# A change to a kernel

A Trainium2 kernel in raw Bass. Each change is traced through the code before it is run; then its result is given, and at the end why.

## The inputs

From the reference program:

~~~python
kernel_name = 'mk_hybrid_d2_jaxref_r8_a70ec0'
~~~

The reference program's inputs, by name, type and shape:

~~~text
L0_attn_a_hidden_states: float32 [8, 256, 256]
L0_attn_a_Wq: float32 [256, 256]
L0_attn_a_Wk: float32 [256, 256]
L0_attn_a_Wv: float32 [256, 256]
L0_attn_a_Wo: float32 [256, 256]
L0_attn_b_Wq: float32 [256, 256]
L0_attn_b_bq: float32 [256]
L0_attn_b_Wk: float32 [256, 256]
L0_attn_b_bk: float32 [256]
L0_attn_b_Wv: float32 [256, 256]
L0_attn_b_bv: float32 [256]
L0_attn_b_Wo: float32 [256, 256]
L0_attn_b_bo: float32 [256]
L0_ffn_weight: float32 [256, 256]
L0_ffn_scale_weight: float32 [256]
L0_ffn_bias: float32 [256]
L1_attn_a_qkv_w: float32 [768, 256]
L1_attn_a_qkv_norm_w: float32 [256]
L1_attn_a_proj_w: float32 [256, 256]
L1_attn_a_proj_norm_w: float32 [256]
L1_attn_a_norm_w: float32 [256]
L1_attn_a_s: float32 [16]
L1_attn_b_Wq: float32 [256, 256]
L1_attn_b_Wk: float32 [256, 256]
L1_attn_b_Wv: float32 [256, 256]
L1_attn_b_Wo: float32 [256, 256]
L1_attn_b_bo: float32 [256]
L1_attn_b_lq1: float32 [8]
L1_attn_b_lq2: float32 [8]
L1_attn_b_lk1: float32 [8]
L1_attn_b_lk2: float32 [8]
L1_ffn_W1: float32 [1024, 256]
L1_ffn_W2: float32 [256, 1024]
L1_ffn_W3: float32 [1024, 256]
~~~

## The kernel

This version passes the check below. Parts that the changes do not touch are left out, as marked.

~~~python
from contextlib import ExitStack
import concourse.bass as bass
from concourse import mybir
F32 = mybir.dt.float32
F32R = mybir.dt.float32r
ALU = mybir.AluOpType
ACT = mybir.ActivationFunctionType
AX = mybir.AxisListType
P = 128
B = 8
S = 256
C = 256
CT = C // P
TT = S // P
HID = 1024
HT = HID // P
# ... lines 17 to 27 left out
    def __init__(self, name, kind, slots=0, rows=0, groups=0, depth=0, n_max=0, n_exp=0, n_out=0, scale=1.0):
        self.name, self.kind = name, kind
        self.slots, self.rows, self.groups, self.depth = slots, rows, groups, depth
        self.n_max, self.n_exp, self.n_out, self.scale = n_max, n_exp, n_out, scale
ATTN_A0 = dict(slots=2, rows=64, groups=8, depth=16, n_max=8, n_exp=8, n_out=4, scale=0.25)
RET1 = dict(slots=2, rows=64, groups=8, depth=16, n_max=0, n_exp=8, n_out=4)
ROUNDS = 8
TERMS = 48
ATTN_B0 = dict(n_max=2, n_exp=2, n_out=4, scale=0.5)
STAGES = [
    Stage("attn_a0", "narrow", **ATTN_A0),
# ... lines 39 to 41 left out
    Stage("ret1", "narrow", **RET1),
# ... lines 43 to 46 left out
def increments(st):
    n = dict(stats=TT, meanvar=TT, vareps=1, rstd=1, xn=TT, xT=1, xh=1, xl=1, y=1, xres=1)
    if st.name == "ret1":
        n.update(rstd_sq=1, ms2=1, ms2e=1, r2=1, rr=1, xh=CT)
    if st.name in ("ffn0", "attn_b0", "attn_b1"):
        n.update(xbias=1)
    if st.kind == "ffn1":
        n.update(y=0, up=HT // 2, silu=HT // 2, hid=HT // 2, hh=HT // 2, hl=HT // 2, down=HT // 2, xres=TT)
    if st.kind in ("narrow", "wide"):
        n.update(qp=1, kp=1, vp=1, qh=1, ql=1, kh=1, kl=1, vev=1)
        n.update(scoresT=st.n_exp, probs=st.n_exp, pv=st.n_exp, outT=st.n_out, out_tok=st.n_out,
                 normed=st.n_out, aT=1, ah=1, al=1)
        if st.n_max:
            n.update(scores=st.n_max, rowmax=st.n_max, maxT=1, maxh=1, maxl=1, recip=st.n_out)
# ... lines 61 to 67 stand in the diff
        n.update(qp=1, kp=1, vp=1, qev=1, kev=1, vev=1, halves=TT * 2 * len(PAIRS), prod=TT * PRODS,
                 summed=TT * PRODS, clamped=TT, smax=TT, less=TT, probs=TT, psum=TT, recip=TT, lamrec=TT, part1=TT, part2=TT, normed=TT, outT=TT,
                 clip=1, sq=1, ssq=1, ssqe=1, hpow=1, inrange=1, hr=1, hn=1, aT=1, ah=1, al=1)
    if st.name == "ret1":
        n.update(n1=1, n2=1, sq1=1, sq2=1, e1=1, e2=1, rn1=1, rn2=1)
        n.update(ah=CT)
    if st is STAGES[-1]:
        n.update(stored=16)
# ... lines 76 to 80 left out
        self.sem = {k: ctx.enter_context(nc.semaphore(f"s_{k}")) for k in names}
# ... lines 82 to 87 left out
def build(nc, T, out):
    ctx = ExitStack()
    with ctx:
        def sb(name, shape, dt=F32):
            return ctx.enter_context(nc.sbuf_tensor(name, shape, dt))
        def sem(name):
            return ctx.enter_context(nc.semaphore(name))
        sig = Signals(ctx, nc)
# ... lines 96 to 101 left out
        with nc.sbuf_tensor("below", [P, 1024], F32), nc.sbuf_tensor("w2_staged", [P, 2, HT, C], F32R) as w2_staged:
# ... lines 103 to 105 left out
        W = {}
        def weights(**sizes):
            for n, cols in sizes.items():
# ... lines 109 to 115 stand in the diff
                nc.sbuf_tensor("a0_V1", [P, TT, 16, 32], F32) as a0_V1, nc.sbuf_tensor("a0_V2", [P, TT, 16, 32], F32) as a0_V2, \
                nc.sbuf_tensor("a0_pr2", [P, 1024], F32) as a0_pr2, nc.sbuf_tensor("a0_pr3", [P, 1024], F32) as a0_pr3:
            pass
        weights(w1=HID, w3=HID)
        with nc.sbuf_tensor("a0_K2", [P, ROUNDS, S], F32R) as a0_K2, nc.sbuf_tensor("a0_V3", [P, TT, 16, 32], F32) as a0_V3, \
                nc.sbuf_tensor("a0_OS", [P, 3, S], F32) as a0_OS:
            pass
        with nc.sbuf_tensor("mask", [P, 16, S], F32) as mask:
# ... lines 124 to 150 left out
        V = sb("V", [P, TT, 16, 32])
# ... lines 152 to 156 left out
        prob_bufs = [sb(f"pr{i}", [P, TT * 512]) for i in range(2)]
        OS = sb("OS", [P, S])
        qt, kt_, vt = (scratch[:, 2048 + n * 512:2560 + n * 512].rearrange("p (t c) -> p t c", t=TT) for n in range(3))
        prods = [prob_bufs[0][:], prob_bufs[1][:], scratch[:, 0:1024], scratch[:, 1024:2048]]
# ... lines 161 to 174 left out
               for k in range(2)]
        r2t, hr0 = sb("r2t", [P, TT]), sb("hr0", [P, 32])
        absw = tmpw.rearrange("p (j n) -> p j n", j=4)
# ... lines 178 to 185 stand in the diff
        q_dram = nc.dram_tensor("q_stack", [2, 2, 2, P, S], F32, kind="Internal").ap()
        k_dram = nc.dram_tensor("k_stack", [2, 2, 2, P, S], F32, kind="Internal").ap()
        SC = [ctx.enter_context(nc.psum_tensor(f"SC{i}", [P, 1024], F32)) for i in range(2)]
# ... lines 189 to 193 left out
        negs_done, ones_done, k_ready, had_done = sem("negs_done"), sem("ones_done"), sem("k_ready"), sem("had_done")
# ... lines 195 to 205 left out
        NEEDS = {"ffn0": "f0", "attn_b0": "b0_o", "ret1": "r1_o", "ffn1": "w2", "attn_b1": "b1_o"}
# ... lines 207 to 211 left out
        def load_raw(eng, n, arrived):
            eng.dma_start(raw_view(n), T[n].rearrange("(t p) n -> p t n", p=P)).then_inc(arrived[raw_part(n)], 16)
# ... lines 214 to 238 left out
            def wait(name, k, alone=apart):
                eng.wait_ge(sig.sem[name], i * per[name] + (base[name] + k))
                if alone:
                    eng.sem_inc(passed, 1)
# ... lines 243 to 263 left out
        def due(g, offset):
            b, r = divmod(g - offset, ROUNDS)
            return [b] if r == 0 and 0 <= b < B else []
# ... lines 267 to 272 left out
            def wait(name, b, k):
                if 0 <= b < B:
                    eng.wait_ge(sig.sem[name], b * per[name] + base[name] + k)
                    if apart:
                        eng.sem_inc(passed, 1)
# ... lines 278 to 285 left out
        def _(sp):
            for b in range(B):
                sp.dma_start(x[:, b, :].rearrange("p (t c) -> p t c", t=TT),
                             T["hidden"][b].rearrange("(t p) c -> p t c", p=P)).then_inc(x_in if b else x0_in, 16)
                if b == 0:
                    for n in A0:
                        sp.dma_start(a0_raw[n], T[n].rearrange("(t p) n -> p t n", p=P)).then_inc(a0_in, 16)
                    for dst, src in ((ident[:], T["ident"]), (negs[:], T["r1_s"].rearrange("(a n) -> a n", a=1).to_broadcast([P, 16])),
                                     (diff[:], T["diff"])):
                        sp.dma_start(dst, src).then_inc(first_in, 16)
            for dst, src in ((caus[:], T["caus"]), (had_raw[:], T["had"]), (sel_raw, T["sel"])):
                sp.dma_start(dst, src).then_inc(const_in, 16)
            for dst, n in ((bq, "b0_bq"), (bk, "b0_bk"), (qkvn, "r1_qkvn"), (projn, "r1_projn")):
                sp.dma_start(dst[:], T[n]).then_inc(const_in, 16)
            for dst, n in ((bv[:], "b0_bv"), (bo0[:], "b0_bo"), (bo1[:], "b1_bo"), (bf[:], "f0_b"), (swb, "f0_s"), (nwb[:], "r1_nw")):
                sp.dma_start(dst, T[n].rearrange("(a n) -> a n", a=1).to_broadcast([P, C])).then_inc(const_in, 16)
            for j, n in enumerate(("lq1", "lk1", "lq2", "lk2")):
                sp.dma_start(lamv[:, j, :], T[n].rearrange("(a n) -> a n", a=1).to_broadcast([P, 8])).then_inc(const_in, 16)
            for n in ("f0", "b0_q", "w1"):
                load_raw(sp, n, raw_first)
            for j, n in enumerate(("r1_q", "r1_k", "r1_v", "r1_o")):
                sp.dma_start(absw[:, j, :].rearrange("p (t n) -> p t n", t=CT), T[n].rearrange("(t p) n -> p t n", p=P)).then_inc(abs_in, 16)
            sp.wait_ge(primed, 1)
            for s, st in enumerate(STAGES):
                if st.kind == "narrow":
                    stage_start(sp, s)
                    wait = waits_of(sp, s)
                    Qr, Kr = Q_rings[st.name], K_rings[st.name]
# ... lines 314 to 340 stand in the diff
                            for part in range(2):
                                r = st.rows * u + TERMS + part
                                sp.dma_start(Qr[b % len(Qr)][r:r + 1].bitcast(F32), MT[part][8 * u:8 * u + 8, :].bitcast(F32))\
                                  .then_inc(sig.sem["maxrows"], 16)
                    for g in BAND:
                        if st.name == "attn_a0":
                            for b in due(g, 9):
                                max_rows(b)
                            for b in due(g, -13):
# ... lines 350 to 367 stand in the diff
                        wait("xres", sig.per[s]["xres"])
                        sp.dma_start(out[i].rearrange("(t p) c -> p t c", p=P), x[:, i, :].rearrange("p (t c) -> p t c", t=TT))\
                          .then_inc(sig.sem["stored"], 16)
                    sp.wait_ge(sig.sem["stored"], sig.total["stored"])
        @block.gpsimd
        def _(pool):
# ... lines 374 to 410 left out
            def butterflies():
                pool.wait_ge(raw_in[raw_part("w2")], 16 * 2)
                src, dst = raw_view("w2"), tmpw.rearrange("p (t n) -> p t n", t=HT)
                for stride in (1, 2, 4):
# ... lines 415 to 418 left out
                    src, dst = dst, src
# ... lines 420 to 439 left out
            for s, st in enumerate(STAGES):
                stage_start(pool, s)
                ret = st.name == "ret1"
# ... lines 443 to 486 left out
                if st.kind == "narrow":
                    for g in BAND:
                        if ret:
                            for b in due(g, 14):
# ... lines 491 to 497 stand in the diff
                                rstd_of(b)
                                if b in (1, 3):
# ... lines 500 to 502 left out
        def evac_out(act, st, wait, prev, o):
            wait("pv", o + 1)
            if o:
                wait("out_tok", o)
            else:
                prev("out_tok")
            act.activation(OS[0:65, :], OT[o % 2][0:65, 0:S], ACT.Copy).then_inc(sig.sem["outT"], 1)
        @block.scalar
        def _(act):
# ... lines 512 to 520 left out
            def narrow(s, st):
                ret = st.name == "ret1"
                wait = waits_of(act, s)
                Vr, pr, OSr, ONr = V_rings[st.name], prob_rings[st.name], OS_rings[st.name], ON_rings[st.name]
                a = qscale[:, 0:1] if ret else 1.0
                def x_high(b):
                    wait("xT", b, 1)
                    wait("vp", b - 1, 1)
                    if ret:
# ... lines 530 to 533 left out
                def q_high(b):
                    wait("qp", b, 1)
                    wait("qstore", b - 1, 32)
                    act.activation(joined(QT[0][:]), pb[:], ACT.Copy, scale=a).then_inc(sig.sem["qh"], 1)
                def k_high(b):
                    wait("kp", b, 1)
                    wait("kstore", b - 1, 32)
# ... lines 541 to 547 stand in the diff
                       .then_inc(sig.sem["vev"], 1)
                def max_high(b):
                    wait("maxT", b, 1)
                    wait("maxrows", b - 1, 64)
                    act.activation(MT[0][0:16, :], OT[1][0:16, 0:S], ACT.Copy, scale=-1.0).then_inc(sig.sem["maxh"], 1)
                def probs(b, r):
                    wait("scoresT", b, r + 1)
                    old = b * ROUNDS + r - len(pr)
                    wait("pv", old // ROUNDS, old % ROUNDS // 2 + 1)
                    act.activation(pr[(b * ROUNDS + r) % len(pr)][:], SC[1][:], ACT.Exp, scale=st.scale).then_inc(sig.sem["probs"], 1)
                def out_high(b, o):
                    wait("pv", b, o + 1)
                    n = b * st.n_out + o
                    old = n - len(OSr)
                    wait("out_tok", old // st.n_out, old % st.n_out // 2 + 1)
                    act.activation(OSr[n % len(OSr)], OT[0][:, 0:S], ACT.Copy).then_inc(sig.sem["outT"], 1)
                def a_high(b):
                    wait("aT", b, 1)
                    wait("y", b - 1, 1)
                    if ret:
# ... lines 568 to 571 left out
                def squares(b, src, at, done):
                    for t in range(TT):
                        ins = act.activation(sq[:, t, :], src[:, t, :], ACT.Square, accum_out=ssq[:, at + t:at + t + 1])
# ... lines 575 to 584 stand in the diff
                            squares(b, ONr[b % 2], 0, "sq1")
                        for b in due(g, 17):
                            wait("n1", b, 1)
                            squares(b, ON2, TT, "sq2")
                        for b in due(g, 19):
                            wait("rn2", b, 1)
# ... lines 591 to 603 stand in the diff
                            max_high(b)
                        for b, r in running(g, 12):
                            probs(b, r)
                        for o in range(st.n_out):
# ... lines 608 to 619 left out
            for s, st in enumerate(STAGES):
# ... lines 621 to 644 left out
                def qk_high(b):
                    wait, prev = in_stage(act, s, b)
                    if st.kind == "tokens":
                        for dst, p, ps, done in ((qt, "qp", fp[1], "qev"), (kt_, "kp", fp[2], "kev")):
                            wait(p, 1)
                            if not is_first(b):
                                wait("prod", made("scores", 1) - TT * PRODS)
                            act.activation(dst.rearrange("p t c -> p (t c)"), ps, ACT.Copy).then_inc(sig.sem[done], 1)
# ... lines 653 to 655 left out
                    for parts, p, ps, h, bias in ((QT, "qp", fp[1], "qh", bq), (KT, "kp", fp[2], "kh", bk)):
                        wait(p, 1)
                        prev("scoresT")
                        if parts is QT:
                            for n in range(4):
                                t, r0 = n // 2, 64 * (n % 2)
                                act.activation(QM[0][r0:r0 + 64, n, :], ps[r0:r0 + 64, t * S:(t + 1) * S], ACT.Identity,
                                               bias=bias[r0:r0 + 64, t:t + 1]).then_inc(sig.sem[h], 1)
# ... lines 664 to 667 left out
                def v_out(b):
                    wait, prev = in_stage(act, s, b)
                    if st.kind == "tokens":
                        wait("vp", 1)
                        prev("prod")
                        act.activation(vt.rearrange("p t c -> p (t c)"), fp[3], ACT.Copy).then_inc(sig.sem["vev"], 1)
# ... lines 674 to 678 left out
                def back(i, ahead):
# ... lines 680 to 713 left out
                    if st.kind == "wide":
# ... lines 715 to 717 left out
                        for r in range(st.n_exp):
                            wait("scoresT", r + 1)
                            if r >= 2:
                                wait("pv", (r - 1) * 2)
                            else:
                                prev("pv")
                            act.activation(prob_bufs[r % 2][:], SC[r % 2][:], ACT.Exp, scale=st.scale).then_inc(sig.sem["probs"], 1)
# ... lines 725 to 738 left out
        def _(dve):
            dve.memset(ones[:], 1.0).then_inc(ones_done, 1)
            dve.memset(Vw[:, :, :, 64:65], 1.0).then_inc(ones_done, 1)
            for v in V_rings["attn_a0"]:
                dve.memset(v[:], 1.0).then_inc(ones_done, 1)
# ... lines 744 to 748 left out
            def narrow(s, st):
                ret = st.name == "ret1"
# ... lines 751 to 769 left out
                def normalise(b):
                    scale_of = rstd
                    if ret:
# ... lines 773 to 782 left out
                def x_low(b):
                    wait("xh", b, sig.per[s]["xh"])
                    if ret:
# ... lines 786 to 788 left out
                        ins.then_inc(sig.sem["xl"], 1)
                    else:
                        dve.tensor_tensor(joined(xT[1][:]), pa[:], joined(xT[0][:]).bitcast(F32), ALU.subtract).then_inc(sig.sem["xl"], 1)
                def low(b, parts, ps, high, done):
                    wait(high, b, 1)
                    dve.scalar_tensor_tensor(out=joined(parts[1][:]), in0=ps[:], scalar=a, in1=joined(parts[0][:]).bitcast(F32),
                                             op0=ALU.mult, op1=ALU.subtract).then_inc(sig.sem[done], 1)
                def maximum(b, r):
# ... lines 797 to 803 stand in the diff
                def max_low(b):
                    wait("maxh", b, 1)
                    dve.scalar_tensor_tensor(out=MT[1][0:16, :], in0=OT[1][0:16, 0:S], scalar=-1.0, in1=MT[0][0:16, :].bitcast(F32),
                                             op0=ALU.mult, op1=ALU.subtract).then_inc(sig.sem["maxl"], 1)
                def masked(b, r):
                    wait("scoresT", b, r + 1)
                    old = b * ROUNDS + r - len(pr)
                    wait("pv", old // ROUNDS, old % ROUNDS // 2 + 1)
                    heads = mask[:, r:16:8, :]
                    to, of = (q[:].rearrange("p (u k t) -> p u k t", u=2, k=TT) for q in (pr[(b * ROUNDS + r) % len(pr)], SC[r % 2]))
                    dve.tensor_tensor(to[:, :, 0, :], of[:, :, 0, :], heads, ALU.mult)
                    dve.tensor_tensor(to[:, :, 1, P:S], of[:, :, 1, P:S], heads[:, :, 0:P], ALU.mult).then_inc(sig.sem["probs"], 1)
                def heads_out(b, half):
                    ps = pa if ret and half else OT[1]
                    wait("out_tok", b, half + 1)
                    wait("aT", b - len(ONr), 1)
                    of = ps[:].rearrange("p (t h d) -> p t h d", t=TT, h=8)
                    to = ONr[b % len(ONr)][:, :, 128 * half:128 * half + 128].rearrange("p t (h d) -> p t h d", h=8)
                    if ret:
                        for t in range(TT):
                            ins = dve.tensor_scalar(to[:, t], of[:, t, :, 0:16], 0.25, None, ALU.mult)
                        ins.then_inc(sig.sem["normed"], 1)
                        return
                    dve.reciprocal(rec[:], of[:, :, :, 16]).then_inc(sig.sem["recip"], 1)
                    wait("recip", b, half + 1)
# ... lines 829 to 831 left out
                    ins.then_inc(sig.sem["normed"], 1)
# ... lines 833 to 839 left out
                def a_low(b):
                    wait("ah", b, sig.per[s]["ah"])
                    if ret:
                        for t in range(CT):
                            ins = dve.scalar_tensor_tensor(out=aT[1][:, t, :], in0=pb[:, t * S:(t + 1) * S], scalar=projn[:, t:t + 1],
                                                           in1=aT[0][:, t, :].bitcast(F32), op0=ALU.mult, op1=ALU.subtract)
                        ins.then_inc(sig.sem["al"], 1)
                    else:
                        dve.tensor_tensor(joined(aT[1][:]), pb[:], joined(aT[0][:]).bitcast(F32), ALU.subtract).then_inc(sig.sem["al"], 1)
                def residual(b):
                    wait("y", b, 1)
                    if ret:
                        ins = dve.scalar_tensor_tensor(out=x[:, b, :], in0=ps_y[:], scalar=qscale[:, 1:2], in1=x[:, b, :], op0=ALU.mult, op1=ALU.add)
                    else:
                        ins = dve.tensor_tensor(x[:, b, :], x[:, b, :], ps_y[:], ALU.add)
# ... lines 855 to 883 stand in the diff
                            max_low(b)
                        for b, r in running(g, 0):
# ... lines 886 to 896 left out
                        for b in due(g, 26):
                            a_low(b)
# ... lines 899 to 904 left out
            for s, st in enumerate(STAGES):
                stage_start(dve, s)
                ret = st.name == "ret1"
# ... lines 908 to 929 left out
                    dve.wait_ge(abs_sum, 4)
                    dve.reciprocal(qscale[:, 2:4], qscale[:, 0:2]).then_inc(q_scales, 2)
# ... lines 932 to 937 stand in the diff
                fp = front_psum(st)
                if st.name == "ffn1" and s == 5:
# ... lines 940 to 958 left out
                def x_low(b):
                    wait, prev = in_stage(dve, s, b)
                    wait("xh", 1)
                    dve.tensor_tensor(joined(xT[1][:]), fp[0], joined(xT[0][:]).bitcast(F32), ALU.subtract).then_inc(sig.sem["xl"], 1)
                def qk_low(b):
                    wait, prev = in_stage(dve, s, b)
                    wait("qh", 4)
                    for n in range(4):
                        t, r0 = n // 2, 64 * (n % 2)
# ... lines 968 to 974 left out
                def v_wide(b):
# ... lines 976 to 981 left out
                    ins.then_inc(sig.sem["vev"], 1)
# ... lines 983 to 990 left out
                def score_products(b, t):
# ... lines 992 to 998 left out
                    for u in range(SCORE_SUMS):
                        dst = buffer(b, "scores", t, u)
                        if d in PAIRS:
                            product_of(dst, d).then_inc(sig.sem["halves"], 1)
                            if pairs or t:
                                wait("prod", made("scores", t) - SCORE_SUMS + u)
# ... lines 1005 to 1007 left out
                            dve.tensor_tensor(dst, dst, tok_scores, ALU.add).then_inc(sig.sem["prod"], 1)
                            d += 2
                        else:
                            product_of(dst, d).then_inc(sig.sem["prod"], 1)
                            d += 1
                def value_products(b, t):
                    vv = vt[:, t, :].rearrange("p (h d) -> p h d", h=16)
                    for u in range(4):
                        dst = buffer(b, "values", t, u)
# ... lines 1017 to 1020 left out
                def token_softmax(b, t, between):
# ... lines 1022 to 1024 left out
                    else:
                        wait("prod", made("scores", 1))
                    wait("summed", made("scores", t))
# ... lines 1028 to 1050 left out
                    dve.tensor_tensor(tok_weights, tok_weights, tok_weights2, ALU.add).then_inc(sig.sem["normed"], 1)
                    wait("normed", t + 1)
# ... lines 1053 to 1059 left out
                def maximum(b, r):
# ... lines 1061 to 1063 left out
                    wait("scores", r + 1)
# ... lines 1065 to 1070 left out
                def heads_out(wait, prev, o):
                    wait("out_tok", o + 1)
# ... lines 1073 to 1075 left out
                    else:
                        wait("normed", o)
# ... lines 1078 to 1082 left out
                    ins.then_inc(sig.sem["normed"], 1)
                def back(i, ahead):
# ... lines 1085 to 1117 left out
                    if st.kind == "tokens":
                        ahead(0)
                        wait("vev", 1)
# ... lines 1121 to 1129 left out
                    if st.kind in ("wide", "tokens"):
                        wait("ah", 1)
                        dve.tensor_tensor(joined(aT[1][:]), pa[:], joined(aT[0][:]).bitcast(F32), ALU.subtract).then_inc(sig.sem["al"], 1)
# ... lines 1133 to 1154 left out
        def _(pe):
            def narrow(s, st, turn, channels_out, tokens_out, w):
                ret = st.name == "ret1"
                wait = waits_of(pe, s)
                wq, wk, wv, wo = w
                Qr, Kr, Vr, pr, OSr, ONr = (ring[st.name] for ring in (Q_rings, K_rings, V_rings, prob_rings, OS_rings, ON_rings))
# ... lines 1161 to 1190 stand in the diff
                            ins = pe.matmul(SC[0][:, 512 * u + S * (g % 2):512 * u + S * (g % 2) + S], Qr[b % len(Qr)][rows, g, t * P:(t + 1) * P],
                                            Kr[b % len(Kr)][rows, g, :], start=True, stop=True)
                    ins.then_inc(sig.sem["scores"], 1)
                def max_turned(b):
                    wait("rowmax", b, ROUNDS)
                    wait("normed", b - 2, TT)
                    m0 = 16 * (b % 2)
                    for t in range(TT):
                        ins = pe.transpose(OT[1][0:16, t * P:(t + 1) * P], mx[:, t, m0:m0 + 16], ident[:])
# ... lines 1200 to 1208 stand in the diff
                        if r == 0:
                            wait("maxrows", b, 64)
                        before = b * ROUNDS + r - 1
                        to, depth = SC[1], TERMS + 2
                    wait("probs", before // ROUNDS, before % ROUNDS + 1)
                    for kt in range(TT):
                        t0 = P * kt if ret else 0
                        for u in range(2):
                            rows, c = slice(64 * u, 64 * u + depth), 512 * u + S * kt
                            ins = pe.matmul(to[:, c + t0:c + S], Kr[b % len(Kr)][rows, r, kt * P:(kt + 1) * P], Qr[b % len(Qr)][rows, r, t0:S],
                                            start=True, stop=True)
                    ins.then_inc(sig.sem["scoresT"], 1)
                def attend(b, o):
                    if o == 0:
                        wait("vev", b, 1)
                        wait("outT", b - 1, st.n_out)
# ... lines 1225 to 1227 left out
                    for kt in range(TT):
                        t0 = P * kt if ret else 0
                        for n in range(4):
                            r, u = 2 * o + n // 2, n % 2
                            p = pr[(b * ROUNDS + r) % len(pr)][:].rearrange("p (u k t) -> p u k t", u=2, k=TT)
                            ins = pe.matmul(OT[0][32 * n:32 * n + 32, t0:S], Vr[b % len(Vr)][:, kt, 2 * r + u, :], p[:, u, kt, t0:S],
                                            start=kt == 0, stop=kt == 1, tile_position=(0, 32 * n), skip_group_check=True)
                    ins.then_inc(sig.sem["pv"], 1)
                def to_tokens(b, half):
                    ps = pa if ret and half else OT[1]
                    wait("outT", b, 2 * half + 2)
# ... lines 1239 to 1244 stand in the diff
                        wait("xres", b - 3, 1)
                        wait("normed", b - 1, 1)
                    else:
                        wait("maxl", b + 1, 1)
                        wait("normed", b - 1, TT)
                    for o in (2 * half, 2 * half + 1):
                        for t in range(TT):
                            c = S * t + P * (o % 2)
                            ins = pe.transpose(ps[:, c:c + P], OSr[(b * st.n_out + o) % len(OSr)][:, t * P:(t + 1) * P], ident[:])
# ... lines 1254 to 1260 stand in the diff
                    wait("al", b, 1)
                    wait("xres", b - 1, 1)
                    if ret:
                        wait("normed", b + 1, 1)
                        wait("normed", b + 2, 1)
                    else:
                        wait("kl", b + 5, 1)
                    tokens_out(OT[1] if ret else pa, aT, wo, "y")
                for g in BAND:
                    if ret:
# ... lines 1271 to 1293 stand in the diff
                            max_turned(b)
                        for b, r in running(g, 0):
                            scores(b, r)
                        for b, r in running(g, 12):
                            scores_t(b, r)
                        for o in range(st.n_out):
# ... lines 1300 to 1319 left out
            pe.wait_ge(ones_done, 2 + len(V_rings["attn_a0"]))
            for s, st in enumerate(STAGES):
# ... lines 1322 to 1365 left out
                def qk(b):
                    wait, prev = in_stage(pe, s, b)
                    if pre:
                        wait("xl", 1)
# ... lines 1370 to 1376 left out
                def sums(b, kind, t):
                    wait, prev = in_stage(pe, s, b)
                    terms, width, ps = (SCORE_SUMS, 512, SC[t]) if kind == "scores" else (4, C, OT[t])
                    for n in range(terms):
                        m = made(kind, t) - terms + n
                        wait("prod", m + 1)
                        for c in range(0, 1024, width):
                            dst = ps[:, c:c + width] if kind == "scores" else ps[:, 0:C]
# ... lines 1385 to 1388 left out
                def scores(b, r):
# ... lines 1390 to 1392 left out
                    for n in range(4):
                        dst, t = SC[r % 2][:, n * S:(n + 1) * S], r
                        ins = three(pe, dst, [q[:, n, t * P:(t + 1) * P] for q in QM], [q[:, n // 2, :] for q in KT], True, True)
                    ins.then_inc(sig.sem["scores"], 1)
                def scores_t(b, r):
# ... lines 1398 to 1400 left out
                    for kt in range(TT):
                        dst = SC[r % 2][:, kt * 512:(kt + 1) * 512]
# ... lines 1403 to 1407 left out
                    ins.then_inc(sig.sem["scoresT"], 1)
                def early(b):
                    wait, prev = in_stage(pe, s, b)
                    wait("kl", CT)
                    wait("vev", 1)
                    for r in range(EARLY):
                        scores(b, r)
                def back(i, ahead):
                    wait, prev = in_stage(pe, s, i)
                    if st.kind == "ffn0":
                        wait("xl", 1)
# ... lines 1419 to 1421 left out
                    if st.kind == "ffn1":
# ... lines 1423 to 1440 left out
                        wait("xl", 1)
# ... lines 1442 to 1448 left out
                    if st.kind == "tokens":
# ... lines 1450 to 1459 left out
                        wait("al", 1)
                        tokens_out(pb, aT, W["b1_o"], "y")
                    if st.kind == "wide":
                        wait("rowmax", st.n_max)
# ... lines 1464 to 1468 left out
                        def attend(r):
                            wait("probs", r + 1)
                            p = prob_bufs[r % 2][:].rearrange("p (k h t) -> p k h t", k=TT, h=2)
                            for u in range(2):
# ... lines 1473 to 1477 left out
                                ins.then_inc(sig.sem["pv"], 1)
                        def to_tokens(o):
                            wait("outT", o + 1)
                            if o >= 2:
                                wait("normed", o - 1)
                            for t in range(TT):
                                ins = pe.transpose((pb, pa)[o % 2][:, t * 65:(t + 1) * 65], OS[0:65, t * P:(t + 1) * P], ident[0:65, 0:65])
                            ins.then_inc(sig.sem["out_tok"], 1)
# ... lines 1486 to 1497 left out
                        wait("normed", st.n_out)
                        turn(ON, pa, "aT")
                        ahead(3)
                        wait("al", 1)
# ... lines 1502 to 1519 left out
def _layouts(inputs):
    import numpy as np
    a = {k: np.asarray(inputs[v]) for k, v in _WEIGHTS.items()}
    half, d, j = np.meshgrid(np.arange(2), np.arange(16), np.arange(8), indexing="ij")
    qk16 = ((half * 8 + j) * 16 + d).ravel()
    d, half, j = np.meshgrid(np.arange(8), np.arange(2), np.arange(16), indexing="ij")
    qk8 = (j * 16 + 2 * d + half).ravel()
    g, half, d = np.meshgrid(np.arange(8), np.arange(2), np.arange(16), indexing="ij")
# ... lines 1528 to 1564 left out
~~~

## The check

Each version is built for the chip and then run in the instruction-level simulator with its race detector on. The run must end, and the outputs must be finite and agree with the reference within bounds. A version can fail by a data race, a semaphore race, a deadlock, NaN or inf, wrong values, a read of memory that it has not written, or a refusal by the build. The simulator fills memory that was never written with NaN and refuses most reads of bytes that still belong to an earlier tile. The race detector takes semaphore waits and drains, with what follows from them, as order. Queue order serves between TensorE's matmuls and transposes, except in the row-tile case below; on another engine it does not order a compute instruction's write after an earlier compute instruction's read, whatever the distance. It also counts as data races, when nothing orders them, two engines on one PSUM bank and 32-partition quadrant, reads included; two matmuls from different row tiles of one tiling mode into one bank and quadrant; and two Pool instructions in which different Q7 cores both read or both write the same 16 partitions, the cores being counted from each operand's start partition. A wait on an engine's compute instruction covers its earlier compute instructions. Most reads of SBUF or PSUM bytes last written under another tensor's name are refused, padding included.

## Change 1, to the kernel above

~~~diff
--- before.py
+++ after.py
@@ -61,7 +61,8 @@
     if st.kind == "wide":
         n.update(qh=4, ql=4, kh=CT, kl=CT, pv=4)
     if st.kind == "narrow":
-        n.update(pv=st.n_out, out_tok=TT, normed=TT, qstore=32, kstore=32, qload=32 * st.slots, kload=32 * st.slots)
+        n.update(pv=st.n_out, out_tok=TT, normed=TT, qstore=32, kstore=32, qload=32 * st.slots, kload=32 * st.slots,
+                 qload2=32 * st.slots, kload2=32 * st.slots)
         if st.n_max:
             n.update(recip=TT, maxrows=32 * st.slots)
     if st.kind == "tokens":
@@ -109,7 +110,7 @@
                 W[n] = (sb(f"{n}_h", [P, CT, cols], F32R), sb(f"{n}_l", [P, CT, cols], F32R))
         weights(a0_q=C, a0_k=C, a0_v=C, a0_o=C)
         with nc.sbuf_tensor("r1_K1", [P, ROUNDS, S], F32R) as r1_K1, nc.sbuf_tensor("r1_V1", [P, TT, 16, 32], F32) as r1_V1, \
-                nc.sbuf_tensor("r1_pr2", [P, 1024], F32) as r1_pr2, nc.sbuf_tensor("r1_pr3", [P, 1024], F32) as r1_pr3:
+                nc.sbuf_tensor("r1_pr2", [P, 1024], F32) as r1_pr2, nc.sbuf_tensor("r1_V2", [P, TT, 16, 32], F32) as r1_V2:
             pass
         weights(f0=C, b0_q=C, b0_k=C, b0_v=C, b0_o=C)
         with nc.sbuf_tensor("a0_Q2", [P, ROUNDS, S], F32R) as a0_Q2, nc.sbuf_tensor("a0_K1", [P, ROUNDS, S], F32R) as a0_K1, \
@@ -178,8 +179,8 @@
         Q_rings = {"attn_a0": [Qs[:, n * 2048:(n + 1) * 2048].rearrange("p (g t) -> p g t", g=ROUNDS) for n in range(2)] + [a0_Q2[:]]}
         Q_rings["ret1"] = Q_rings["attn_a0"][0:2]
         K_rings = {"attn_a0": [Ks, a0_K1, a0_K2], "ret1": [Ks, r1_K1]}
-        V_rings = {"attn_a0": [V, a0_V1, a0_V2, a0_V3], "ret1": [V, r1_V1]}
-        prob_rings = {"attn_a0": prob_bufs + [a0_pr2, a0_pr3], "ret1": prob_bufs + [r1_pr2, r1_pr3]}
+        V_rings = {"attn_a0": [V, a0_V1, a0_V2, a0_V3], "ret1": [V, r1_V1, r1_V2]}
+        prob_rings = {"attn_a0": prob_bufs + [a0_pr2, a0_pr3], "ret1": prob_bufs + [r1_pr2]}
         OS_rings = {"attn_a0": [OS[:]] + [a0_OS[:, n, :] for n in range(3)],
                     "ret1": [OS[:]] + [scratch[:, 512 + n * S:768 + n * S] for n in range(2)]}
         ON_rings = {"attn_a0": [ON[:]], "ret1": [ON[:], scratch[:, 0:512].rearrange("p (t c) -> p t c", t=TT)]}
@@ -314,27 +315,31 @@
                     def store(b, low, stored, loaded, parts, dram):
                         wait(low, b, 1)
                         wait(loaded, b - 2, 64)
+                        wait(loaded + "2", b - 2, 64)
                         for term in range(2):
                             sp.dma_start(dram[b % 2, :, term].rearrange("u p t -> p u t"), parts[term][:].bitcast(F32))\
                               .then_inc(sig.sem[stored], 16)
-                    def fetch(dst, rows, src, arrived):
-                        sp.dma_start(dst[rows].bitcast(F32), src).then_inc(sig.sem[arrived], 16)
-                    def load_q(b):
-                        wait("scoresT", b - len(Qr), ROUNDS)
+                    def fetch(ring, b, rows, half, src, arrived):
+                        sp.dma_start(ring[b % len(ring)][rows, 4 * half:4 * half + 4, :].bitcast(F32), src[:, 4 * half:4 * half + 4, :])\
+                          .then_inc(sig.sem[arrived], 16)
+                    def load_q(b, half):
+                        wait("scoresT", b - len(Qr), 4 * half + 4)
                         wait("qstore", b, 32)
+                        arrived = ("qload", "qload2")[half]
                         for u in range(st.slots):
                             r0 = st.rows * u
-                            fetch(Qr[b % len(Qr)], slice(r0, r0 + 32), q_dram[b % 2, u].rearrange("t (d j) n -> (t d) j n", j=ROUNDS), "qload")
-                            fetch(Qr[b % len(Qr)], slice(r0 + 32, r0 + 48), q_dram[b % 2, u, 0].rearrange("(d j) n -> d j n", j=ROUNDS), "qload")
-                    def load_k(b):
+                            fetch(Qr, b, slice(r0, r0 + 32), half, q_dram[b % 2, u].rearrange("t (d j) n -> (t d) j n", j=ROUNDS), arrived)
+                            fetch(Qr, b, slice(r0 + 32, r0 + 48), half, q_dram[b % 2, u, 0].rearrange("(d j) n -> d j n", j=ROUNDS), arrived)
+                    def load_k(b, half):
                         if s == 0 and b == 0:
                             sp.wait_ge(k_ready, 2 * len(Kr))
-                        wait("scoresT", b - len(Kr), ROUNDS)
+                        wait("scoresT", b - len(Kr), 4 * half + 4)
                         wait("kstore", b, 32)
+                        arrived = ("kload", "kload2")[half]
                         for u in range(st.slots):
                             r0 = st.rows * u
-                            fetch(Kr[b % len(Kr)], slice(r0, r0 + 16), k_dram[b % 2, u, 0].rearrange("(d j) n -> d j n", j=ROUNDS), "kload")
-                            fetch(Kr[b % len(Kr)], slice(r0 + 16, r0 + 48), k_dram[b % 2, u].rearrange("t (d j) n -> (t d) j n", j=ROUNDS), "kload")
+                            fetch(Kr, b, slice(r0, r0 + 16), half, k_dram[b % 2, u, 0].rearrange("(d j) n -> d j n", j=ROUNDS), arrived)
+                            fetch(Kr, b, slice(r0 + 16, r0 + 48), half, k_dram[b % 2, u].rearrange("t (d j) n -> (t d) j n", j=ROUNDS), arrived)
                     def max_rows(b):
                         wait("maxl", b, 1)
                         for u in range(st.slots):
@@ -350,18 +355,21 @@
                                 store(b, "kl", "kstore", "kload", KT, k_dram)
                             for b in due(g, -11):
                                 store(b, "ql", "qstore", "qload", QT, q_dram)
-                            for b in due(g, -5):
-                                load_q(b)
-                            for b in due(g, -4):
-                                load_k(b)
+                            for half in range(2):
+                                for b in due(g, 4 * half - 8):
+                                    load_q(b, half)
+                                for b in due(g, 4 * half - 6):
+                                    load_k(b, half)
                         else:
-                            for b in due(g, -7):
+                            for b in due(g, -12):
                                 store(b, "ql", "qstore", "qload", QT, q_dram)
-                            for b in due(g, -5):
+                            for b in due(g, -10):
                                 store(b, "kl", "kstore", "kload", KT, k_dram)
-                                load_q(b)
-                            for b in due(g, -4):
-                                load_k(b)
+                            for half in range(2):
+                                for b in due(g, 3 * half - 9):
+                                    load_q(b, half)
+                                for b in due(g, 3 * half - 8):
+                                    load_k(b, half)
                 if s == len(STAGES) - 1:
                     for i in range(B):
                         wait, prev = in_stage(sp, s, i)
@@ -491,7 +499,7 @@
                                 norm_scale(b, "sq1", "e1", "rn1", 1e-6, 0)
                             for b in due(g, 17):
                                 norm_scale(b, "sq2", "e2", "rn2", F32_EPS, TT)
-                            for b in due(g, -13):
+                            for b in due(g, -20):
                                 rstd_of(b)
                         else:
                             for b in due(g, -22):
@@ -541,7 +549,7 @@
                     act.activation(joined(KT[0][:]), pa[:], ACT.Copy, scale=a).then_inc(sig.sem["kh"], 1)
                 def v_out(b):
                     if b == 0:
-                        act.wait_ge(ones_done, 2 + len(V_rings["attn_a0"]) + (1 if ret else 0))
+                        act.wait_ge(ones_done, 2 + len(V_rings["attn_a0"]) + (2 if ret else 0))
                     wait("vp", b, 1)
                     wait("pv", b - len(Vr), st.n_out)
                     act.activation(Vr[b % len(Vr)][:, :, :, 0:16], pb[:].rearrange("p (t h d) -> p t h d", t=TT, h=16), ACT.Copy, scale=a)\
@@ -575,10 +583,10 @@
                     ins.then_inc(sig.sem[done], 1)
                 for g in BAND:
                     if ret:
-                        for b in due(g, -4):
+                        for b in due(g, -8):
                             v_out(b)
                         for o in range(st.n_out):
-                            for b in due(g, 4 + 2 * o):
+                            for b in due(g, 3 + 2 * o):
                                 out_high(b, o)
                         for b in due(g, 14):
                             wait("normed", b, TT)
@@ -591,13 +599,13 @@
                             for t in range(TT):
                                 ins = act.activation(ONr[b % 2][:, t, :], ON2[:, t, :], ACT.Copy, scale=hr[:, TT + t:TT + t + 1])
                             ins.then_inc(sig.sem["n2"], 1)
-                        for b in due(g, 22):
+                        for b in due(g, 26):
                             a_high(b)
-                        for b in due(g, -10):
+                        for b in due(g, -15):
                             x_high(b)
-                        for b in due(g, -8):
+                        for b in due(g, -13):
                             q_high(b)
-                        for b in due(g, -6):
+                        for b in due(g, -11):
                             k_high(b)
                     else:
                         for b in due(g, 8):
@@ -797,7 +805,7 @@
                     if r == 0:
                         wait("maxT", b - 2, 1)
                     wait("scores", b, r + 1)
-                    t, k = divmod(r, 4)
+                    k, t = divmod(r, 2)
                     m0 = 16 * (b % 2)
                     dve.tensor_reduce(mx[:, t, m0:m0 + 16].rearrange("p (u g) -> p u g", u=2)[:, :, 2 * k:2 * k + 2],
                                       SC[0][:].rearrange("p (u g k) -> p u g k", u=2, g=2), AX.X, ALU.max).then_inc(sig.sem["rowmax"], 1)
@@ -855,29 +863,29 @@
                     ins.then_inc(sig.sem["xres"], 1)
                 for g in BAND:
                     if ret:
+                        for b in due(g, 26):
+                            a_low(b)
                         for b, r in running(g, 0):
                             masked(b, r)
-                        for b in due(g, -9):
+                        for b in due(g, -15):
                             x_low(b)
-                        for b in due(g, -7):
+                        for b in due(g, -12):
                             low(b, QT, pb, "qh", "ql")
-                        for b in due(g, -5):
+                        for b in due(g, -10):
                             low(b, KT, pa, "kh", "kl")
-                        for b in due(g, 9):
+                        for b in due(g, 10):
                             heads_out(b, 0)
                         for b in due(g, 13):
                             heads_out(b, 1)
                         for b in due(g, 16):
                             first_norm(b)
-                        for b in due(g, 22):
-                            a_low(b)
-                        for b in due(g, 28):
+                        for b in due(g, 31):
                             residual(b)
-                        for b in due(g, -14):
+                        for b in due(g, -21):
                             stats(b)
-                        for b in due(g, -13):
+                        for b in due(g, -20):
                             mean_square(b)
-                        for b in due(g, -11):
+                        for b in due(g, -18):
                             normalise(b)
                     else:
                         for b in due(g, 9):
@@ -932,6 +940,7 @@
                 if ret:
                     dve.wait_ge(mask_done, 1)
                     dve.memset(r1_V1[:], 1.0).then_inc(ones_done, 1)
+                    dve.memset(r1_V2[:], 1.0).then_inc(ones_done, 1)
                 if st.kind == "narrow":
                     narrow(s, st)
                     continue
@@ -1161,30 +1170,33 @@
                 def x_turned(b):
                     wait("xn", b, TT)
                     wait("kl", b - 1, 1)
-                    if ret:
-                        wait("normed", b - 3, TT)
-                    else:
+                    if not ret:
                         wait("xres", b - 6, 1)
                     turn(xn, pa, "xT")
                 def q_out(b):
                     wait("xl", b, 1)
                     wait("vev", b - 1, 1)
-                    wait("al", b - (4 if ret else 5), 1)
+                    wait("al", b - 5, 1)
                     channels_out(pb, wq, "qp")
                 def k_out(b):
                     wait("xl", b, 1)
+                    if ret:
+                        wait("normed", b - 3, TT)
                     channels_out(pa, wk, "kp")
                 def v_out(b):
                     wait("ql", b, 1)
                     tokens_out(pb, xT, wv, "vp")
+                def loaded(b, r):
+                    if r in (0, 4):
+                        wait("qload" if r == 0 else "qload2", b, 64)
+                        wait("kload" if r == 0 else "kload2", b, 64)
                 def scores(b, r):
+                    loaded(b, r)
                     if r == 0:
-                        wait("qload", b, 64)
-                        wait("kload", b, 64)
                         wait("rowmax", b - 1, ROUNDS)
                     else:
                         wait("rowmax", b, r)
-                    t, k = divmod(r, 4)
+                    k, t = divmod(r, 2)
                     for g in (2 * k, 2 * k + 1):
                         for u in range(2):
                             rows = slice(64 * u, 64 * u + TERMS)
@@ -1200,9 +1212,7 @@
                     ins.then_inc(sig.sem["maxT"], 1)
                 def scores_t(b, r):
                     if ret:
-                        if r == 0:
-                            wait("qload", b, 64)
-                            wait("kload", b, 64)
+                        loaded(b, r)
                         before = b * ROUNDS + r - 2
                         to, depth = SC[r % 2], TERMS
                     else:
@@ -1239,6 +1249,7 @@
                     if half and not ret:
                         wait("normed", b, 1)
                     elif half:
+                        wait("xl", b + 3, 1)
                         wait("kl", b + 2, 1)
                         wait("normed", b - 1, TT)
                     elif ret:
@@ -1254,7 +1265,7 @@
                     ins.then_inc(sig.sem["out_tok"], 1)
                 def a_turned(b):
                     wait("n2" if ret else "normed", b, 1 if ret else TT)
-                    wait("vev", b + (3 if ret else 4), 1)
+                    wait("vev", b + 4, 1)
                     wait("al", b - 1, 1)
                     turn(ONr[b % len(ONr)], pb, "aT")
                 def y_out(b):
@@ -1271,23 +1282,23 @@
                         for b, r in running(g, 0):
                             scores_t(b, r)
                         for o in range(st.n_out):
-                            for b in due(g, 3 + 2 * o):
+                            for b in due(g, 2 + 2 * o):
                                 attend(b, o)
                         for b in due(g, 8):
                             to_tokens(b, 0)
                         for b in due(g, 12):
                             to_tokens(b, 1)
-                        for b in due(g, 22):
+                        for b in due(g, 25):
                             a_turned(b)
-                        for b in due(g, 26):
+                        for b in due(g, 28):
                             y_out(b)
-                        for b in due(g, -10):
+                        for b in due(g, -16):
                             x_turned(b)
-                        for b in due(g, -8):
+                        for b in due(g, -13):
                             q_out(b)
-                        for b in due(g, -6):
+                        for b in due(g, -11):
                             k_out(b)
-                        for b in due(g, -4):
+                        for b in due(g, -9):
                             v_out(b)
                     else:
                         for b in due(g, 8):
~~~

### Trace

1. The diff, hunk by hunk.
 - `increments`: new counters `qload2`, `kload2`, 64 per batch.
 - Allocation: `r1_pr3` gives way to `r1_V2` (both 4096 B per partition).
 - Rings: ret1 V ring has 3 slots, prob ring 3.
 - SP: Q and K loads are split by rounds 0-3 and 4-7. `store` waits for both halves. attn_a0 loads sit at offsets -8, -4 (Q) and -6, -2 (K). ret1 stores sit at -12/-10, Q loads at -9/-6, K loads at -8/-5.
 - Pool: ret1 `rstd_of` at -20.
 - ACT: `ones_done` +2, ret1 offsets moved.
 - DVE: `maximum` uses `divmod(r, 2)`, ret1 offsets moved, `r1_V2` memset.
 - PE: new waits on pa, `loaded(b, r)`, `divmod(r, 2)` in `scores`, `xl` wait in `to_tokens`, `vev` b+4 in `a_turned`, ret1 offsets moved.

2. Counts. One `load_q(b, half)` issues 2 slots x 2 fetches x 16 = 64 on its semaphore, matching `32 * st.slots` and the wait of 64. The name list is in left-out lines. Closed for the counts.

3. `r1_V2`. K1 takes 8192 B, and V1, pr2 and V2 take 4096 B each, 20480 in all, the same size as the five weights laid over it. V2 falls on b0_o. Its memset is on DVE after the earlier stages. The wide stage's residual lines are left out, so its order after the b0_o reads is not fully visible. The memset covers all 32 columns. `ones_done` reaches 6 + 2 = 8, and ACT waits for 2 + 4 + 2 = 8 before `v_out(0)`. Closed on the printed lines.

4. Prob ring of 3. `masked(b, r)` at g = 8b+r waits for the reader of entry r-3. For r' = r-3 even, `attend` sits at r'+2; for odd, at r'+1. Both come before r'+3. `old` and the modulus use `len(pr)`. V ring: `v_out(b)` waits `pv` of b-3. `attend(b, 0)` at 8b+2 waits `outT(b-1, 4)`, issued on ACT at 8b+1. No cycle.

5. PSUM pa in ret1, around batch b: `x_turned(b)` 8b-16, `x_low(b)` 8b-15, `to_tokens(b-3, 1)` 8b-12, `heads_out(b-3, 1)` 8b-11, `k_out(b)` 8b-11, `kl(b)` 8b-10. `to_tokens(b-3, 1)` waits `xl` of b; `k_out(b)` waits `normed(b-3, TT)`; `x_turned(b+1)` waits `kl(b)`. Closed.

6. PSUM pb in ret1: `a_turned(b-5)` 8b-15 waits `vev(b-1)`; `q_out(b)` 8b-13 waits `al(b-5)`, which DVE gives at 8b-14; `v_out(b)` waits `ql(b)`. At the tail `a_turned(3)` at 49 waits `vev(7)`, and `v_out(7)` is at 47. Closed.

7. OT[1] in ret1: `y_out(b)` at 8b+28 waits `normed(b+2, 1)` (DVE 8b+26). `residual(b)` is at 8b+31, and `to_tokens(b+3, 0)` at 8b+32 waits `xres(b)`. Closed. The last residual needs g = 87; BAND is left out.

8. `maximum` and `scores`: both map r to (k, t) = divmod(r, 2), so rounds 0-3 use groups 0-3 and rounds 4-7 use groups 4-7. `scoresT` uses group r. Half 0 is groups 0-3, and `loaded` waits at r = 0 and r = 4. Is the overwrite of half h safe? `scoresT(b - len, 4*half+4)` covers the last `scores_t` read of those groups, and in attn_a0 `scores(b', r)` precedes `scores_t(b', r)` by 12 steps on PE. Closed for the data.

9. Can the `qload` increments of two batches mix? PE waits `wait("qload", b, 64)`, meaning value >= base + 64b + 64. That identifies batch b only if batch b+1's DMAs are not issued until batch b's have all landed and PE has passed the wait. The Trainium skill, in its DMA page, says that completion is not FIFO per issuing engine and that two DMAs in flight on one semaphore can satisfy a wait early.

10. Old ret1: `load_q(b+1)` waited `qstore(b+1)`, which follows `ql(b+1)`, which follows `q_out(b+1)`. That sat at g = 8b, after `scores_t(b, 0)` in PE's program, and `scores_t(b, 0)` held the wait on `qload(b)`. So the old order was closed by that chain.

11. New ret1, batches b = 3 and 4. SP issues `load_q(3, 0)` at g = 15 and `load_q(4, 0)` at g = 23. PE waits `qload(3)` in `scores_t(3, 0)` at g = 24.
 - The waits of `load_q(4, 0)` are `scoresT(2, 4)`, from PE g = 19, and `qstore(4)`.
 - `qstore(4)` follows `ql(4)` (DVE g = 20), which follows `q_out(4)` (PE g = 19).
 - Intervening SP waits: `store` of Q(4) at g = 20 waits `qload(2)` and `qload2(2)`; `store` of K(4) at g = 22 waits `kl(4)`, whose `k_out(4)` is at PE g = 21, and `kload(2)`.
 - `load_q(3, 1)` at g = 18 waits `scoresT(1, 8)`; the K loads in between wait `scoresT` of batches 1 and 2, and `kstore(3)`.
 None of these reaches PE g = 24 or waits `qload(3)`. Batch 4's increments can enter `qload` before PE passes its wait for batch 3's.

12. The second half: `load_q(4, 1)` at g = 26 waits `scoresT(2, 8)` from PE g = 23; PE waits `qload2(3)` at g = 28. The next `store` of Q, for batch 5 at g = 28, is the first SP wait on `qload2(3)`, too late. The same holds here.

13. attn_a0, met earlier. Batches 0 and 1: `load_q(0, 0)` at g = -8, `load_q(1, 0)` at g = 0. Its `scoresT` wait is for batch -2 and is skipped. The old `load_q(1)` at g = 3 stood behind `store` K(2) at g = 3, which waits `kl(2)`; the new one stands before it. In the middle, `load_q(b+1, 0)` waits `scoresT(b-2, 4)`, which is PE g = 8b-1, one step short of `scores(b, 0)` at 8b. The old wait for count 8 was PE g = 8b+3, past it. The attn_a0 `q_out` offset is left out, so the `qstore` path is not visible there; in ret1 it is, and step 11 does not depend on it.

14. K in attn_a0, half 1: `load_k(b+1, 1)` at 8b+6 follows `store` K(b+2) at 8b+3, which waits `kload2(b)`. That one is ordered.

15. Weighing. The PSUM rotations, the ring of three and the data reuse close. What this trace does not close is one counter shared by two loads: in ret1 on the printed lines, and very likely already in attn_a0, increments of batch b+1 can enter it before PE has passed `wait("qload", b, 64)`, and may then be able to meet it. The simulator's completion timing may still give right values, but the race detector judges order, so a semaphore race is the forecast. The consequent read of Q before it lands would be a secondary data race.

Verdict before the run: it fails with a semaphore race (chance of passing: 17 in 100).

### Result

The version failed with a semaphore race.

~~~text
SemaphoreRace: SP (I-470) increments semaphore 138:s_kload2 from 449 to 465 and is not ordered after PE (I-8156)'s wait for it >= 449, which can be met by SP (I-432) (incremented it to 401), SP (I-433) (incremented it to 417), SP (I-434) (incremented it to 433), SP (I-435) (incremented it to 449) and also by SP (I-433) (incremented it to 417), SP (I-434) (incremented it to 433), SP (I-435) (incremented it to 449) and this update: on hardware the wait may pass after either.
~~~

## Trying a fix

The values sit at 64b + 1 (the 1 is presumably the base). SP I-432 to I-435 raise `kload2` from 385 to 449, which is batch 6 of attn_a0, and PE waits for 449 in `scores(6, 4)` at g = 52. I-470 starts batch 7 in `load_k(7, 1)` at g = 54. Its `scoresT` wait reaches batch 4, round 7, issued at g = 51. Step 14 relies on `store` of K(b+2) to wait for `kload2(b)`; for b = 6 there is no batch 8. Splitting the loads into halves and issuing them earlier set this off. Each load must follow the previous batch's increments on its own counter. A wait in both loaders supplies that for all four counters and both narrow stages.

~~~diff
--- before.py
+++ after.py
@@ -327,4 +327,5 @@
                         wait("qstore", b, 32)
                         arrived = ("qload", "qload2")[half]
+                        wait(arrived, b - 1, 64)
                         for u in range(st.slots):
                             r0 = st.rows * u
@@ -337,4 +338,5 @@
                         wait("kstore", b, 32)
                         arrived = ("kload", "kload2")[half]
+                        wait(arrived, b - 1, 64)
                         for u in range(st.slots):
                             r0 = st.rows * u
~~~

Every increment for batch b now follows all 64 of batch b-1 on the same counter, so it is ordered after whatever PE's earlier wait counted. Batch 0 skips the wait. The awaited DMAs stand earlier in SP's program and need nothing later, so no cycle arises; counts and space stay as they are. What remains is a fault that this one hid: the ret1 rotation, `r1_V2` over `b0_o`, or a `BAND` that must reach g = 87 and is left out. Chance of passing: 77 in 100.

The patched version passed the check.

The run confirms that the added waits end the report, though not on a chip. They cure it, and give up overlap between successive loads on one counter. "issuing them earlier" is false of this load: `load_k` half 1 moved from offset -4 to -2, while PE's wait moved from round 0 to round 4. "Each load must follow" is too strict: following PE's wait would also serve. Calling 1 the base is a guess at left-out lines.

## Why change 1 failed

Before the change, in attn_a0, the unsplit loads of batch b+1, for b of 2 or more, waited for all 8 `scoresT` of batch b-2, at PE g = 8b+3, past `scores(b, 0)`, which held PE's only load wait.

The deciding rule is in the Trainium skill's DMA page: DMAs in flight on one semaphore can fill each other's count. A chip could read K before it lands.

The trace in hindsight. The forecast was right. Step 9 decided it: the mechanism is the reported one, but step 11 looked for it on `qload` in ret1, while the message falls on attn_a0. Step 9 asks too much, though: an increment ordered after the counted ones, or after the wait, is safe, and the added waits supply the first. Step 14 is false: "load_k(b+1, 1) at 8b+6 follows store K(b+2) at 8b+3 ... That one is ordered". For b = 6 the store would be K(8), outside B = 8. The run settles that this last pair is open; the message does not name the ret1 pairs of steps 11 and 12 or the Q pair of step 13, and the patched version orders them all by the wait for batch b-1 on `arrived`. Step 11 has a slip: the K loads between `load_q(3, 0)` and `load_q(4, 0)` are those of batch 3, at g = 16 and 19, and they wait `scoresT` of batch 1 only, not of batches 1 and 2. Steps 3, 7 and 13 leaned in part on left-out lines.

To carry over. When a load is split and its buffer wait relaxed, check for each semaphore, last batch included, that batch b+1's increments are ordered after batch b's wait or after all the increments that it counts. A wait in a neighbouring batch's store disappears at the end of the loop.
